# Gated attention and feed-forward layers with routed top-two experts

A Trainium2 kernel in Tile, and a series of changes to it. Each change is traced through the code, then its result is given.

The eight token tiles `x[t]` stay in SBUF, and each layer adds its result into them, mostly with `add_scaled`. TensorE does projections and transposes into PSUM banks from `bank()`, and `evac` copies banks to SBUF on VectorE and ScalarE in turn, or on ScalarE alone while `shared_copies[0]` is off. For the sparse layers, `Dispatch` sorts the 2048 pairs of token and expert into `NB` = 23 blocks of 128 places, and `invert` finds for each place the token row to gather and the row of `rows_out` to write. `experts` runs `load`, `up`, `turn_round` and `down` one step apart, with gathers and scatters issued from GpSimd, and `collect` adds the rows back. Tile orders all accesses by tile and slot, except that the scatters of one layer are exempted from waiting for each other by `declare_no_dep`.

## The inputs

The reference program's inputs, by name, type and shape:

~~~text
x: float32 [4, 256, 256]
ctx_512: float32 [4, 256, 64]
g_xattn: float32 [4]
g_ffn: float32 [4]
L0_xattn_W_k: float32 [64, 64]
L0_xattn_b_k: float32 [64]
L0_xattn_ln_gamma: float32 [256]
L0_xattn_ln_beta: float32 [256]
L0_ffn_gate_w: float32 [256, 8]
L0_ffn_gate_b: float32 [8]
L0_ffn_expert_w: float32 [8, 256, 256]
L0_ffn_expert_b: float32 [8, 256]
L1_xattn_Wq: float32 [256, 256]
L1_xattn_Wkv_expand: float32 [512, 64]
L1_xattn_Wout: float32 [256, 256]
L1_ffn_w_gate: float32 [1024, 256]
L1_ffn_w_up: float32 [1024, 256]
L1_ffn_w_down: float32 [256, 1024]
L2_xattn_Wq: float32 [64, 64]
L2_xattn_Wk: float32 [64, 64]
L2_xattn_gamma_raw: float32 []
L2_ffn_w12: float32 [8, 256, 256]
L2_ffn_w3: float32 [8, 256, 128]
L2_ffn_router_w: float32 [8, 256]
L2_ffn_expert_bias: float32 [8]
L2_ffn_sw1: float32 [1024, 256]
L2_ffn_sw2: float32 [1024, 256]
L2_ffn_sw3: float32 [256, 1024]
L3_ffn_W_router: float32 [8, 256]
L3_ffn_W_sgate: float32 [1, 256]
L3_ffn_Ws_gate_up: float32 [256, 1408]
L3_ffn_Ws_down: float32 [704, 256]
L3_ffn_We_gate_up: float32 [8, 256, 352]
L3_ffn_We_down: float32 [8, 176, 256]
~~~

## The kernel

This version passes the check below. Parts that the changes do not touch are left out, as marked.

~~~python
from contextlib import ExitStack, contextmanager
import numpy as np
import concourse.bass as bass
import concourse.tile as tile
from concourse import mybir
from concourse._compat import with_exitstack
from concourse.masks import make_identity
F32 = mybir.dt.float32
BF16 = mybir.dt.bfloat16
U32 = mybir.dt.uint32
AF = mybir.ActivationFunctionType
ALU = mybir.AluOpType
AX = mybir.AxisListType
PSUM = bass.MemoryType.PSUM
ACT = mybir.EngineType.Activation
P = 128
B, S, D, C = 4, 256, 256, 64
NT = B * S // P
HT = NT // 2
TH = HT * P
KC = D // P
E = 8
# ... lines 23 to 30 left out
ROUND = 12582912.0
NEG = -1.0e30
LOWEST = -3.0e38
# ... lines 34 to 38 left out
CW_END = CW_V1 + H1 * D1
CHUNKS2S = [P] * (SH2 // P)
CHUNKS3S = [min(P, SH3 - c) for c in range(0, SH3, P)]
NB = (2 * B * S + E * (P - 1)) // P
@with_exitstack
def flamingo(ctx: ExitStack, tc: tile.TileContext, a: dict, out: bass.AP):
    nc = tc.nc
    const = ctx.enter_context(tc.tile_pool(name="const", bufs=1))
    wpool = ctx.enter_context(tc.tile_pool(name="wpool", bufs=10))
    xtp = ctx.enter_context(tc.tile_pool(name="xtp", bufs=2))
    xnp = ctx.enter_context(tc.tile_pool(name="xnp", bufs=10))
    tmp = ctx.enter_context(tc.tile_pool(name="tmp", bufs=4))
    small = ctx.enter_context(tc.tile_pool(name="small", bufs=4))
    pools = {}
    @contextmanager
    def psum(stage, singles, doubles):
        with ExitStack() as both:
            for n, bufs in ((1, singles), (2, doubles)):
                if bufs:
                    pools[n] = both.enter_context(
                        tc.tile_pool(name=f"ps{n}_{stage}", bufs=bufs, space=PSUM, reuse_waits="tile")
                    )
            yield
    def bank(dtype=F32):
        return pools[1].tile([P, 512 if dtype == F32 else 1024], dtype, tag="b1", name="b1")
    def banks():
        return pools[2].tile([P, 2, 512], F32, tag="b2", name="b2")
    stage = ctx.enter_context(ExitStack())
    stage.enter_context(psum("l01", 8, 0))
    def sm(shape, name, dtype=F32):
        return small.tile([P, *shape], dtype, tag=name, name=name)
    def t512(name):
        return tmp.tile([P, 512], F32, tag="t512", name=name)
    turn, shared_copies = [0], [True]
    def evac(dst, src):
        turn[0] ^= 1
        if turn[0] and shared_copies[0]:
            nc.vector.tensor_copy(dst, src)
        else:
            nc.scalar.copy(dst, src)
    def weights(src, width):
        w = wpool.tile([P, 1024], F32, tag="w", name="w")
        nc.sync.dma_start(w[:, :width], src)
        return w
    in_l1 = ctx.enter_context(ExitStack())
    l1 = in_l1.enter_context(tc.tile_pool(name="l1", bufs=1))
    until_l1 = ctx.enter_context(ExitStack())
    kv1 = until_l1.enter_context(tc.tile_pool(name="kv1", bufs=1))
    va = kv1.tile([P, NT, H1, 32], F32, tag="va1", name="va1")
    nc.gpsimd.memset(va[:, :, :, D1 + 1 :], 0.0)
    nc.gpsimd.memset(va[:, :, :, D1 : D1 + 1], 1.0)
    ctxT = const.tile([P, 2, S], F32, tag="ctxT", name="ctxT")
    nc.scalar.dma_start(ctxT, a["ctxT"])
    cw = const.tile([P, CW_END], F32, tag="cw", name="cw")
    nc.scalar.dma_start(cw[:, :CW_K1], a["cw"][:, :CW_K1])
    bk = const.tile([P, C + 1], F32, tag="bk", name="bk")
# ... lines 95 to 97 left out
    for t in range(NT):
        xt = const.tile([P, D], F32, tag=f"x{t}", name=f"x{t}")
        nc.sync.dma_start(xt, xv[t])
        x.append(xt)
    rows = const.tile([P, 2, D], F32, tag="rows", name="rows")
    nc.sync.dma_start(rows[:, 0, :], a["ln_gamma"].partition_broadcast(P))
    nc.sync.dma_start(rows[:, 1, :], a["ln_beta"].partition_broadcast(P))
    gates = const.tile([P, 2, 4], F32, tag="gates", name="gates")
    nc.sync.dma_start(gates[:, 0, :], a["g_xattn"].partition_broadcast(P))
    nc.sync.dma_start(gates[:, 1, :], a["g_ffn"].partition_broadcast(P))
    gam = const.tile([P, 1], F32, tag="gam", name="gam")
    nc.sync.dma_start(gam, a["gamma_raw"].partition_broadcast(P))
    nc.sync.dma_start(cw[:, CW_K1:], a["cw"][:, CW_K1:])
    router = const.tile([P, KC, 3 * E + 1], F32, tag="router", name="router")
    nc.sync.dma_start(router, a["router"])
    rbias = const.tile([P, 2, E], F32, tag="rbias", name="rbias")
    nc.sync.dma_start(rbias[:, 0, :], a["gate_b"].partition_broadcast(P))
    nc.sync.dma_start(rbias[:, 1, :], a["expert_bias"].partition_broadcast(P))
    ebias = const.tile([16, P], F32, tag="ebias", name="ebias")
# ... lines 117 to 119 left out
    had = const.tile([P, P], F32, tag="had", name="had")
    nc.sync.dma_start(had, a["hadamard"])
    ident = const.tile([P, P], F32, tag="ident", name="ident")
    make_identity(nc, ident)
    ones = const.tile([P, P], F32, tag="ones", name="ones")
    nc.gpsimd.memset(ones, 1.0)
    iota = const.tile([P, E], F32, tag="iota", name="iota")
    nc.gpsimd.iota(iota, [[1, E]], base=0, channel_multiplier=0, allow_small_or_imprecise_dtypes=True)
    neghalf = const.tile([P, HT], F32, tag="neghalf", name="neghalf")
    nc.gpsimd.memset(neghalf, -0.5)
    def gate(kind, layer):
        return gates[:, kind, layer : layer + 1]
# ... lines 132 to 145 left out
    def normalized(h, mv, rstd, shift):
        tiles = []
        for i in range(HT):
            xn = xnp.tile([P, D], F32, tag="xn", name="xn")
            nc.scalar.activation(
                xn, x[h * HT + i], AF.Identity, bias=shift[:, i : i + 1], scale=rstd[:, i : i + 1]
            )
            tiles.append(xn)
        return tiles
    def layernorm(h):
# ... lines 156 to 165 left out
        for i in range(HT):
            xn = xnp.tile([P, D], F32, tag="xn", name="xn")
            nc.vector.tensor_scalar(
                xn, x[h * HT + i], mv[:, i, 0:1], rstd[:, i : i + 1], ALU.subtract, ALU.mult
            )
            tiles.append(xn)
        return tiles
    def transposed(tiles):
        xt = xtp.tile([P, KC, TH], F32, tag="xnT", name="xnT")
        for kc in range(KC):
            pt = bank()
            for i, xn in enumerate(tiles):
                nc.tensor.transpose(pt[:, i * P : (i + 1) * P], xn[:, kc * P : (kc + 1) * P], ident)
            evac(xt[:, kc, :], pt)
        return xt
    def project(dst, lhs, rhs):
        for kc in range(KC):
            nc.tensor.matmul(dst, lhs(kc), rhs(kc), start=kc == 0, stop=kc == KC - 1)
    def route(xt, c0, n):
        pl = bank()[:, : HT * n].rearrange("p (t e) -> p t e", e=n)
        for i in range(HT):
            project(
                pl[:, i, :], lambda kc: xt[:, kc, i * P : (i + 1) * P], lambda kc: router[:, kc, c0 : c0 + n]
            )
        return pl
    def in_order(engine=mybir.EngineType.PE):
        return tc.manual_schedule(engines={engine})
    def top2(vals, hot):
# ... lines 194 to 199 left out
        nc.vector.tensor_copy(at, i8[:, :, 0:2])
        io = iota.unsqueeze(1).to_broadcast([P, HT, E])
        for n in range(2):
            nc.vector.tensor_tensor(hot[:, n], io, at[:, :, n : n + 1].to_broadcast([P, HT, E]), ALU.is_equal)
    class Dispatch:
        def __init__(self, name, pool, hot, combine, ff, parts):
            self.name, self.pool = name, pool
            mask = self.sm([NT + 1, E], "d_mask", BF16)
            nc.gpsimd.memset(mask[:, NT, :], 0.0)
            nc.vector.tensor_add(mask[:, :NT, :], hot[:, 0], hot[:, 1])
            pr = bank()[:, : (NT + 1) * E].rearrange("p (t e) -> p t e", e=E)
            for t in (NT, *range(NT)):
                r = (t + 1) % (NT + 1)
                nc.tensor.matmul(
                    pr[:, r:, :], onesb, mask[:, t : t + 1, :].to_broadcast([P, NT + 1 - r, E]),
                    start=t == NT, stop=False, skip_group_check=True,
                )
            nc.tensor.matmul(pr, before, mask, start=False, stop=True, skip_group_check=True)
            nb = self.sm([E], "d_nb")
            nc.vector.tensor_scalar(nb, pr[:, NT, :], 1.0 / P, 0.5 - 0.5 / P, ALU.mult, ALU.add)
            nc.vector.tensor_scalar_add(nb, nb, ROUND)
            nc.vector.tensor_scalar(nb, nb, ROUND, None, ALU.subtract)
            before_e = self.sm([E, E], "d_before")
            nc.vector.tensor_mul(before_e, lower, nb.unsqueeze(1).to_broadcast([P, E, E]))
            first = self.sm([E], "d_first")
            nc.vector.tensor_reduce(first, before_e, AX.X, ALU.add)
            end = self.sm([E], "d_end")
            nc.vector.tensor_add(end, first, nb)
            nc.vector.tensor_scalar_mul(first, first, float(P))
            place = self.sm([NT, E], "d_place")
            nc.vector.tensor_tensor(place, pr[:, :NT, :], first.unsqueeze(1).to_broadcast([P, NT, E]), ALU.add)
            pick = self.sm([2, NT, E], "d_pick")
            nc.vector.tensor_mul(pick, hot, place.unsqueeze(1).to_broadcast([P, 2, NT, E]))
            at = self.sm([2, NT], "d_at")
            nc.vector.tensor_reduce(at, pick, AX.X, ALU.add)
            at = at.rearrange("p n t -> p (n t)")
            blk = self.sm([2 * NT], "d_blk")
            nc.vector.tensor_scalar(blk, at, 1.0 / P, 0.5 / P - 0.5, ALU.mult, ALU.add)
            nc.vector.tensor_scalar_add(blk, blk, ROUND)
            nc.vector.tensor_scalar(blk, blk, ROUND, None, ALU.subtract)
            spot = self.sm([2 * NT], "d_spot")
            nc.vector.scalar_tensor_tensor(spot, blk, -float(P), at, ALU.mult, ALU.add)
            ended = self.sm([NB, E], "d_ended")
            nc.vector.tensor_tensor(
                ended, block.unsqueeze(2).to_broadcast([P, NB, E]), end.unsqueeze(1).to_broadcast([P, NB, E]),
                ALU.is_ge,
            )
            of = self.sm([NB], "d_expert")
            nc.vector.tensor_reduce(of, ended, AX.X, ALU.add)
            nc.vector.tensor_scalar(of, of, float(E - 1), float(P), ALU.min, ALU.mult)
            self.of = self.sm([NB], "d_of", U32)
            nc.vector.tensor_copy(self.of, of)
            width = KC * 2 * ff + parts * D
            self.spots = []
            for h in range(2):
                w = pool.tile([P, width], F32, tag="d_w", name="d_w", bufs=6)
                hot_spot = w.bitcast(BF16)[:, : NT * P].rearrange("p (i c) -> p i c", c=P)
                nc.vector.tensor_tensor(
                    hot_spot, spot[:, h * NT : (h + 1) * NT].unsqueeze(2).to_broadcast([P, NT, P]),
                    column.unsqueeze(1).to_broadcast([P, NT, P]), ALU.is_equal,
                )
                self.spots.append(hot_spot)
            w = pool.tile([P, width], F32, tag="d_w", name="d_w", bufs=6).bitcast(BF16)
            in_block = w[:, : 2 * NT * NB].rearrange("p (i c) -> p i c", c=NB)
            nc.vector.tensor_tensor(
                in_block, blk.unsqueeze(2).to_broadcast([P, 2 * NT, NB]),
                block.unsqueeze(1).to_broadcast([P, 2 * NT, NB]), ALU.is_equal,
            )
            self.pairs = w[:, 2 * NT * NB : 8 * NT * NB].rearrange("p (i v c) -> p i v c", v=3, c=NB)
            nc.vector.tensor_tensor(
                self.pairs, in_block.unsqueeze(2).to_broadcast([P, 2 * NT, 3, NB]),
                pair.unsqueeze(3).to_broadcast([P, 2 * NT, 3, NB]), ALU.mult,
            )
            nc.vector.tensor_mul(pick, hot, combine.unsqueeze(1).to_broadcast([P, 2, NT, E]))
            self.coef = self.sm([2, NT], "d_coef")
            nc.vector.tensor_reduce(self.coef, pick, AX.X, ALU.add)
        def sm(self, shape, name, dtype=F32):
            return self.pool.tile([P, *shape], dtype, tag=name, name=name, bufs=1)
        def indices(self, ap):
            return bass.IndirectOffsetOnAxis(ap=ap, axis=0)
        def invert(self):
            pr = bank()[:, : 3 * NB]
            for i in range(2 * NT):
                nc.tensor.matmul(
                    pr, self.spots[i // NT][:, i % NT, :], self.pairs[:, i].rearrange("p v c -> p (v c)"),
                    start=i == 0, stop=i == 2 * NT - 1,
                )
            pr = pr.rearrange("p (v c) -> p v c", v=3)
            tok = self.sm([NB], "d_tok")
            nc.vector.tensor_copy(tok, pr[:, 1])
            nc.vector.scalar_tensor_tensor(tok, pr[:, 0], float(P), tok, ALU.mult, ALU.add)
            self.token = self.sm([NB], "d_token", U32)
            nc.vector.tensor_copy(self.token, tok)
            none = self.sm([NB], "d_none")
            nc.vector.scalar_tensor_tensor(none, pr[:, 2], 0.0, unread, ALU.is_equal, ALU.mult)
            nc.vector.scalar_tensor_tensor(tok, pr[:, 2], float(NT * P), tok, ALU.mult, ALU.add)
            self.to = self.sm([NB], "d_to", U32)
            nc.vector.tensor_add(self.to, tok, none)
        def experts(self, src, ff, parts):
            hs = ff // parts
            state = {}
            def load(n):
                w = self.pool.tile([P, KC * 2 * ff + parts * D], F32, tag="d_w", name="d_w", bufs=6)
                first = nc.values_load(
                    self.of[0:1, n : n + 1], engines=[mybir.EngineType.SP], min_val=0, max_val=(E - 1) * P,
                    skip_runtime_bounds_check_because="the number of experts is clamped to E - 1 above",
                )
                nc.sync.dma_start(w, src[bass.ds(first, P), :])
                xb = self.pool.tile([P, D], F32, tag="d_x", name="d_x", bufs=6)
                nc.gpsimd.indirect_dma_start(
                    out=xb, out_offset=None, in_=rows_in, in_offset=self.indices(self.token[:, n : n + 1])
                )
                pt = bank()[:, :D]
                for kc in range(KC):
                    nc.tensor.transpose(pt[:, kc * P : (kc + 1) * P], xb[:, kc * P : (kc + 1) * P], ident)
                xbT = self.pool.tile([P, KC, P], F32, tag="d_xT", name="d_xT", bufs=3)
                evac(xbT.rearrange("p k t -> p (k t)"), pt)
                state[n] = w, xbT
            def up(n):
                w, xbT = state[n]
                pg = bank()[:, : 2 * ff]
                project(pg, lambda kc: xbT[:, kc, :], lambda kc: w[:, kc * 2 * ff : (kc + 1) * 2 * ff])
                hb = self.pool.tile([P, ff], F32, tag="d_h", name="d_h", bufs=3)
                nc.scalar.activation(hb, pg[:, :ff], AF.Silu)
                nc.vector.tensor_mul(hb, hb, pg[:, ff:])
                state[n] = w, hb
            def turn_round(n):
                w, hb = state[n]
                pt = bank()[:, : parts * P]
                for c in range(parts):
                    nc.tensor.transpose(pt[:hs, c * P : (c + 1) * P], hb[:, c * hs : (c + 1) * hs], ident)
                hbT = self.pool.tile([P, parts * P], F32, tag="d_hT", name="d_hT", bufs=3)
                evac(hbT[:hs], pt[:hs])
                state[n] = w, hbT
            def down(n):
                w, hbT = state.pop(n)
                po = bank()[:, :D]
                for c in range(parts):
                    c0 = KC * 2 * ff + c * D
                    nc.tensor.matmul(
                        po, hbT[:hs, c * P : (c + 1) * P], w[:hs, c0 : c0 + D], start=c == 0, stop=c == parts - 1
                    )
                y = self.pool.tile([P, D], F32, tag="d_y", name="d_y", bufs=5)
                evac(y, po)
                sent = nc.gpsimd.indirect_dma_start(
                    out=rows_out, out_offset=self.indices(self.to[:, n : n + 1]), in_=y, in_offset=None
                )
                if n:
                    tc.declare_no_dep(sent.ins, group=self.name, reason="all pairs have rows of their own")
                tc.add_to_no_dep_group(self.name, sent.ins)
            for step in range(NB + 3):
                for lag, piece in enumerate((load, up, turn_round, down)):
                    if 0 <= step - lag < NB:
                        piece(step - lag)
        def collect(self):
            rows = rows_out[: 3 * NT * P].rearrange("(n t p) d -> n t p d", t=NT, p=P)
            for t in range(NT):
                y = self.pool.tile([P, 2, D], F32, tag="d_yt", name="d_yt", bufs=3)
                nc.sync.dma_start(y, rows[1:, t].rearrange("n p d -> p n d"))
                for n in range(2):
                    add_scaled(t, y[:, n], self.coef[:, n, t : t + 1])
                yield
    def add_scaled(t, val, scale):
        nc.vector.scalar_tensor_tensor(x[t], val, scale, x[t], ALU.mult, ALU.add)
    by_exp = [False]
    def swiglu(dst, w, hs, xt):
        pg = [bank(), bank()]
        for side in range(2):
            project(
                pg[side][:hs],
                lambda kc: w[:, (side * KC + kc) * hs : (side * KC + kc + 1) * hs],
                lambda kc: xt[:, kc, :],
            )
        sil = t512("sil")
        if by_exp[0]:
            nc.scalar.activation(sil[:hs, :], pg[0][:hs], AF.Exp, scale=-1.0)
            nc.vector.tensor_scalar_add(sil[:hs, :], sil[:hs, :], 1.0)
            nc.vector.reciprocal(sil[:hs, :], sil[:hs, :])
            nc.vector.tensor_mul(sil[:hs, :], pg[0][:hs], sil[:hs, :])
        else:
            nc.scalar.activation(sil[:hs, :], pg[0][:hs], AF.Silu)
        nc.vector.tensor_mul(dst, pg[1][:hs], sil[:hs, :])
    def shared_weights(name, sizes):
        return [(weights(a[name + "_s"][j, :, : 4 * hs + D], 4 * hs + D), hs) for j, hs in enumerate(sizes)]
    class Sparse:
        def __init__(self, hid, name, sizes, router, scale, ff, parts):
            self.hid, self.name, self.router, self.scale = hid, name, router, scale
            self.ff, self.parts = ff, parts
            self.ws = shared_weights(name, sizes)
            self.hot = hid.tile([P, 2, NT, E], F32, tag="hot", name="hot")
            self.combine = hid.tile([P, NT, E], F32, tag="combine", name="combine")
            self.pieces = []
        def turn(self, h, tiles):
            xt = transposed(tiles)
            for i, xn in enumerate(tiles):
                t = h * HT + i
                nc.sync.dma_start(rows_in[t * P : (t + 1) * P, :], xn)
            self.pieces.append(self.shared(h, xt))
            return xt
        def choose(self, h, xt):
            half = slice(h * HT, (h + 1) * HT)
            self.router(h, xt, self.hot[:, :, half], self.combine[:, half])
        def shared(self, h, xt):
            ws = self.ws
            hT = self.hid.tile([P, SH2 // P, TH], F32, tag="hT", name="hT")
            for j, (w, hs) in enumerate(ws):
                swiglu(hT[:hs, j, :], w, hs, xt)
                yield
            for i in range(HT):
                po = bank()[:, :D]
                for j, (w, hs) in enumerate(ws):
                    nc.tensor.matmul(
                        po, hT[:hs, j, i * P : (i + 1) * P], w[:hs, 4 * hs : 4 * hs + D],
                        start=j == 0, stop=j == len(ws) - 1,
                    )
                add_scaled(h * HT + i, po, self.scale(h, i))
                yield
        def work(self, h, n):
            for _ in range(n):
                next(self.pieces[h])
        def dispatch(self, pool):
            self.disp = Dispatch(self.name, pool, self.hot, self.combine, self.ff, self.parts)
        def left(self):
            for h in range(2):
                yield from self.pieces[h]
        def experts(self):
            self.disp.experts(a[self.name + "_r"], self.ff, self.parts)
    until_l1.enter_context(in_order())
    graph = const.tile([P, NT, S], F32, tag="graph", name="graph")
    gsim = kv1.tile([P, NT, S], F32, tag="gsim", name="gsim")
    def graph_projections(qkT2):
        for side, c0 in enumerate((CW_Q2, CW_K2)):
            pk = bank()
            for i in range(2):
                nc.tensor.matmul(
                    pk[half(i), :], cw[half(i), c0 : c0 + C], ctxT[half(i)].rearrange("c h s -> c (h s)"),
                    start=True, stop=True,
                )
            evac(qkT2[:, side].rearrange("c h s -> c (h s)"), pk)
# ... lines 439 to 449 left out
    def graph_rounds():
        for t in range(NT):
            left = gsim[:, t, :]
            for k in range(0, TOPK2, 8):
                m8 = sm([8], "g_m8")
                nc.vector.max(out=m8, in_=left)
                if k + 8 < TOPK2:
                    work = kv1.tile([P, S], F32, tag="g_work", name="g_work", bufs=3)
# ... lines 458 to 461 left out
            nc.vector.scalar_tensor_tensor(
                graph[:, t, :], gsim[:, t, :], m8[:, last : last + 1], graph[:, t, :], ALU.is_ge, ALU.mult
            )
            yield
    rounds = graph_rounds()
    def graph_rows(n):
        for _ in range(n):
            next(rounds, None)
# ... lines 470 to 479 left out
    kT = kv1.tile([P, 4, B * S], F32, tag="kT1", name="kT1")
    def half(i):
        return slice(C * i, C * (i + 1))
    def keys1(j):
# ... lines 484 to 490 left out
        for i in range(2):
            src = pk[i].rearrange("p (h s) -> p h s", h=2)
            if i:
                nc.vector.tensor_scalar(dst[:, :, i, :], src, bk[:, C : C + 1], None, ALU.add)
            else:
                nc.scalar.activation(dst[:, :, i, :], src, AF.Identity, bias=bk[:, C : C + 1])
# ... lines 497 to 505 left out
    wq1 = [l1.tile([P, 2 * FF1], BF16, tag=f"wq1_{n}", name=f"wq1_{n}") for n in range(3)]
    mw = l1.tile([P, 3], F32, tag="mw", name="mw")
    rmw = l1.tile([P, 3], F32, tag="rmw", name="rmw")
    wsums = [sm([2], "w_sum") for _ in range(3)]
    def ternary_sum(n):
        wsum = wsums[n]
        for j in range(2):
            nc.scalar.activation(
                wq1[n][:, j * FF1 : (j + 1) * FF1], raw[n][j], AF.Abs, accum_out=wsum[:, j : j + 1]
            )
    def ternary_mean(n):
        pw = bank()[:, :2]
        nc.tensor.matmul(pw, ones, wsums[n], start=True, stop=True)
        m, r = mw[:, n : n + 1], rmw[:, n : n + 1]
        nc.vector.tensor_reduce(m, pw, AX.X, ALU.add)
        nc.vector.tensor_scalar(m, m, 1.0 / (FF1 * D), 1e-5, ALU.mult, ALU.max)
        nc.vector.reciprocal(r, m)
    def ternary_scale(n):
        for w in raw[n]:
            nc.scalar.activation(w, w, AF.Copy, bias=ROUND, scale=rmw[:, n : n + 1])
    def ternary_clip(n):
        for w in raw[n]:
            nc.vector.tensor_scalar(w, w, ROUND - 1.0, ROUND + 1.0, ALU.max, ALU.min)
    def ternary_round(n):
        for j, w in enumerate(raw[n]):
            nc.scalar.activation(wq1[n][:, j * FF1 : (j + 1) * FF1], w, AF.Copy, bias=-ROUND)
# ... lines 532 to 544 left out
    with tc.tile_pool(name="l0a", bufs=1) as lp:
# ... lines 546 to 559 left out
        kvn = lp.tile([P, 2, 2, 2, C], F32, tag="kvn", name="kvn")
        for i in range(2):
            nc.vector.tensor_tensor(
                kvn[:, :, i], pn[i].rearrange("p (h j) c -> p h j c", h=2),
                bk[:, :C].unsqueeze(1).unsqueeze(1).to_broadcast([P, 2, 2, C]), ALU.add,
            )
        xt = transposed(tiles0)
        mean = lp.tile([P, 2], F32, tag="kvmean", name="kvmean")
        nc.vector.tensor_reduce(mean, pk.rearrange("c (h s) -> c h s", h=2), AX.X, ALU.add)
        nc.vector.tensor_scalar_mul(mean, mean, -1.0 / S)
        keys = lp.tile([P, 2, 2, S], F32, tag="keys0", name="keys0")
        for h in range(2):
            nc.vector.tensor_scalar(keys[:, 0, h, :], pk[:, h * S : (h + 1) * S], mean[:, h : h + 1], None, ALU.add)
        nc.vector.tensor_mul(keys[:, 1], keys[:, 0], rows[:, 0:1, :].to_broadcast([P, 2, S]))
        def out_of(h, xt):
            po = bank()[:, :S]
# ... lines 576 to 602 left out
        def factors(square):
            ve = sm([HT], "s0_ve")
            nc.vector.tensor_scalar(ve, square, 1.0 / (S * 256.0), 1e-6, ALU.mult, ALU.add)
            rstd = sm([HT], "s0_rstd")
            nc.gpsimd.tensor_tensor(rstd, ve, neghalf, ALU.pow)
            return rstd
        def softmax0(pss, rstd, between=lambda: None):
            nc.vector.tensor_scalar_mul(rstd, rstd, 1.0 / 16.0)
            sim = lp.tile([P, HT, S], F32, tag="sim", name="sim", bufs=2)
            nmax = sm([HT], "s0_max")
            ssum = sm([HT], "s0_sum")
            for i in range(HT):
                nc.vector.scalar_tensor_tensor(
                    sim[:, i, :], pss[i // 2][:, i % 2, :], rstd[:, i : i + 1], rows[:, 1, :], ALU.mult, ALU.add
                )
                if i % 2:
# ... lines 619 to 628 left out
        def add0(h, sim, ssum):
            rec = sm([HT], "s0_rec")
            nc.vector.reciprocal(rec, ssum)
            nc.vector.tensor_scalar_mul(rec, rec, gate(0, 0))
            for i in range(HT):
                add_scaled(h * HT + i, sim[:, i, :], rec[:, i : i + 1])
        stats1 = statistics(1)
        eb_parts = tc.dram_tile([3, E * D], BF16, name="eb_parts")
        for n in range(3):
            eb_n = const.tile([16, P], BF16, tag=f"eb_{n}", name=f"eb_{n}")
# ... lines 639 to 642 left out
        eb = const.tile([P, 2 * D], BF16, tag="eb", name="eb")
# ... lines 644 to 651 left out
        qkT2 = lp.tile([P, 2, 2, S], F32, tag="qkT2", name="qkT2")
# ... lines 653 to 667 left out
    l1a = until_l1.enter_context(tc.tile_pool(name="l1a", bufs=2))
    identb = const.tile([P, P], BF16, tag="identb", name="identb")
    nc.vector.tensor_copy(identb, ident)
    onesb = const.tile([P, P], BF16, tag="onesb", name="onesb")
    nc.gpsimd.memset(onesb, 1.0)
    cmask = const.tile([P, 3, P], BF16, tag="cmask", name="cmask")
    nc.gpsimd.memset(cmask, 0.0)
    for blk in (0, 2):
        nc.gpsimd.affine_select(
            out=cmask[:, blk, :], in_=cmask[:, blk, :], pattern=[[-1, P]], compare_op=ALU.is_ge, fill=NEG,
            base=0, channel_multiplier=1,
        )
    rows_in = tc.dram_tile([NT * P, D], F32, name="rows_in")
    rows_out = tc.dram_tile([(3 * NT + NB) * P, D], F32, name="rows_out")
    column = const.tile([P, P], F32, tag="column", name="column")
    nc.gpsimd.iota(column, [[1, P]], base=0, channel_multiplier=0, allow_small_or_imprecise_dtypes=True)
    pair = const.tile([P, 2 * NT, 3], BF16, tag="pair", name="pair")
    for i, (pattern, base, step) in enumerate(
        (([[0, 2], [1, NT]], 0, 0), ([[0, 2], [0, NT]], 0, 1), ([[1, 2], [0, NT]], 1, 0))
    ):
        nc.gpsimd.iota(
            pair[:, :, i].rearrange("p (n t) -> p n t", n=2), pattern, base=base, channel_multiplier=step,
            allow_small_or_imprecise_dtypes=True,
        )
    before = const.tile([P, P], BF16, tag="before", name="before")
    nc.gpsimd.affine_select(
        out=before, in_=onesb, pattern=[[1, P]], compare_op=ALU.is_ge, fill=0.0, base=-1, channel_multiplier=-1
    )
    lower = const.tile([P, E, E], F32, tag="lower", name="lower")
    nc.gpsimd.memset(lower, 1.0)
    nc.gpsimd.affine_select(
        out=lower, in_=lower, pattern=[[1, E], [-1, E]], compare_op=ALU.is_ge, fill=0.0, base=-1,
        channel_multiplier=0,
    )
    block = const.tile([P, NB], F32, tag="block", name="block")
    nc.gpsimd.iota(block, [[1, NB]], base=0, channel_multiplier=0, allow_small_or_imprecise_dtypes=True)
    unread = const.tile([P, NB], F32, tag="unread", name="unread")
    nc.gpsimd.iota(unread, [[P, NB]], base=3 * NT * P, channel_multiplier=1, allow_small_or_imprecise_dtypes=True)
    in_l0f = until_l1.enter_context(ExitStack())
    l0f = in_l0f.enter_context(tc.tile_pool(name="l0f", bufs=2))
    def dense(i, xt, counts):
        pes = [bank() for _ in range(E // 2)]
        for j, pe in enumerate(pes):
            nc.tensor.matmul(
                pe, onesb[32 * j : 32 * j + 3, :], eb[32 * j : 32 * j + 3, :], start=True, stop=False
            )
        means = []
        for j, pe in enumerate(pes):
            for kc in range(KC):
                nc.tensor.matmul(
                    pe, xt[:, kc, i * P : (i + 1) * P], ws0[j][:, kc * 2 * D : (kc + 1) * 2 * D],
                    start=False, stop=kc == KC - 1,
                )
            if j % 2 == 0:
                re = l0f.tile([P, 4, D], F32, tag="re", name="re", bufs=3)
                means.append(re)
            for e in (2 * j, 2 * j + 1):
                nc.scalar.activation(
                    re[:, e % 4, :], pe[:, (e % 2) * D : (e % 2 + 1) * D], AF.Relu, scale=counts[:, i, e : e + 1]
                )
        return means
    def sum_up(means):
        for re in means:
            for n in (2, 1):
                nc.gpsimd.tensor_add(re[:, :n, :], re[:, :n, :], re[:, n : 2 * n, :])
        nc.gpsimd.tensor_add(means[0][:, 0, :], means[0][:, 0, :], means[1][:, 0, :])
        return means[0][:, 0, :]
    def add_mean(t):
        add_scaled(t, means.pop(t), gate(1, 0))
# ... lines 737 to 751 left out
    def part_of_keys(t):
        keys1(t)
        values1(*divmod(t, 2))
# ... lines 755 to 768 left out
    def choose_and_clip():
        chosen.append(choose(pl))
        ternary_clip(0)
# ... lines 772 to 785 left out
    with ExitStack():
        lp = l1a
        wo = weights(a["l1_wo"], KC * D)
        def row(n):
            return slice(32 * n + D1, 32 * n + D1 + 1)
        def group(n):
            return slice(32 * n, 32 * (n + 1))
        def masked():
            pn = [bank() for _ in range(4)]
            for n in range(4):
                nc.tensor.matmul(
                    pn[n][:, : 3 * P].rearrange("p (a k) -> p a k", a=3)[:, 0::2, :], identb,
                    cmask[:, 0::2, :], start=True, stop=False,
                )
            return pn
        class Maxima:
            def __init__(self, b, xt):
                self.b = b
                tok = slice((b % 2) * S, (b % 2 + 1) * S)
                self.qT = lp.tile([P, 4, S], F32, tag="qT1", name="qT1", bufs=3)
                for j in range(4):
                    pq = bank()[:, :S]
                    project(
                        pq, lambda kc: wq[:, kc * 512 + j * P : kc * 512 + (j + 1) * P],
                        lambda kc: xt[:, kc, tok],
                    )
                    evac(self.qT[:, j, :], pq)
            def score(self, j):
# ... lines 814 to 825 left out
                if j % 2 == 0:
                    self.m3 = lp.tile([P, 2, 4, 3], F32, tag="m31", name="m31")
# ... lines 828 to 832 left out
                if j % 2:
                    m3 = self.m3
                    self.max = lp.tile([P, 2, 4, 2], F32, tag="max1", name="max1")
                    to = [self.max[:, qt].rearrange("p n j -> p j n") for qt in range(2)]
                    nc.vector.tensor_copy(to[0], m3[:, :, :, 0])
                    nc.vector.tensor_tensor(to[1], m3[:, :, :, 1], m3[:, :, :, 2], ALU.min)
            def late(self, j):
                if j % 2 == 0:
# ... lines 841 to 846 left out
                rowsT = lp.tile([8, S], F32, tag="rows1", name="rows1")
# ... lines 848 to 850 left out
        class Sums:
            def __init__(self, b, qT):
                self.b, self.qT = b, qT
                self.att = [lp.tile([P, H1, D1], F32, tag=f"att1_{qt}", name=f"att1_{qt}") for qt in range(2)]
            def score(self, j):
# ... lines 856 to 867 left out
                self.pT = lp.tile([P, 4, 3 * P], F32, tag="pT1", name="pT1")
                for n in range(4):
                    nc.scalar.activation(self.pT[:, n, :], pn[n][:, : 3 * P], AF.Exp, scale=0.25)
                for blk in (0, 2):
                    diagonal = self.pT[:, :, blk * P : (blk + 1) * P]
                    nc.gpsimd.affine_select(
                        out=diagonal, in_=diagonal, pattern=[[0, 4], [1, P]], compare_op=ALU.is_ge, fill=0.0,
                        base=0, channel_multiplier=-1,
                    )
                return self.pT
            def sum(self, j, pT):
# ... lines 879 to 891 left out
                if j % 2:
                    self.oT = lp.tile([P, 2, S], F32, tag="oT1", name="oT1")
                    evac(self.oT, self.acc)
            def late(self, j):
# ... lines 896 to 903 left out
                rec = sm([2, 8, 1], "a1_rec")
                nc.vector.reciprocal(rec, ov[:, :, :, D1 : D1 + 1])
                for qt in range(2):
                    nc.vector.tensor_mul(
# ... lines 908 to 910 left out
            def turn(self):
                self.attT = []
                for qt in range(2):
# ... lines 914 to 919 left out
                    attT = lp.tile([P, D], F32, tag="attT1", name="attT1")
                    evac(attT, pt)
                    self.attT.append(attT)
            def output(self):
                for qt in range(2):
                    attT = self.attT[qt]
                    po = bank()[:, :D]
                    project(
                        po, lambda kc: attT[:, kc * P : (kc + 1) * P], lambda kc: wo[:, kc * D : (kc + 1) * D]
                    )
                    add_scaled(2 * self.b + qt, po, gate(0, 1))
# ... lines 931 to 978 left out
    with tc.tile_pool(name="l1f", bufs=2) as lp:
        gdn = l1.tile([P, 1], F32, tag="gdn", name="gdn")
        nc.vector.tensor_scalar(gdn, mw[:, 2:3], gate(1, 1), 1.0 / 128.0, ALU.mult, ALU.mult)
        had2 = lp.tile([P, 2, 2, P], F32, tag="had2", name="had2", bufs=1)
        nc.gpsimd.tensor_copy(had2[:, 0], had.unsqueeze(1).to_broadcast([P, 2, P]))
        nc.gpsimd.tensor_copy(had2[:, 1, 0], had)
        nc.gpsimd.tensor_scalar_mul(had2[:, 1, 1], had, -1.0)
        class Tile:
            def __init__(self, t, xq, gs, cs):
                self.t, self.xq, self.gs, self.cs = t, xq, gs, cs
            def turn_x(self):
                pt = bank(BF16)
                for kc in range(KC):
                    nc.tensor.transpose(
                        pt[:, kc * P : (kc + 1) * P], self.xq[:, kc * P : (kc + 1) * P], identb
                    )
                self.xqT = lp.tile([P, KC, P], BF16, tag="xqT", name="xqT", bufs=3)
                nc.scalar.copy(self.xqT.rearrange("p k t -> p (k t)"), pt[:, : KC * P])
            def up(self):
                z = lp.tile([P, FF1], F32, tag="z", name="z", bufs=3)
                for c in range(2):
                    pg = []
                    for n in range(2):
                        pg.append(bank())
                        project(
                            pg[n], lambda kc: self.xqT[:, kc, :],
                            lambda kc: wq1[n][:, kc * FF1 + c * 512 : kc * FF1 + (c + 1) * 512],
                        )
                    sil = t512("gs1")
                    nc.scalar.activation(sil, pg[0], AF.Silu, scale=self.gs)
                    nc.vector.tensor_mul(z[:, c * 512 : (c + 1) * 512], pg[1], sil)
                for s in (1, 2):
                    zn = lp.tile([P, FF1], F32, tag="z", name="z", bufs=3)
# ... lines 1012 to 1017 left out
            def turn_z(self):
                self.zT = lp.tile([P, FF1], F32, tag="zT", name="zT")
                for c in range(2):
                    pt = bank()
                    for i in range(4):
                        c0 = (4 * c + i) * P
                        nc.tensor.transpose(pt[:, i * P : (i + 1) * P], self.z[:, c0 : c0 + P], ident)
                    nc.scalar.copy(self.zT[:, c * 512 : (c + 1) * 512], pt)
            def transform(self):
# ... lines 1027 to 1035 left out
                nc.vector.tensor_reduce(hm, pf, AX.XY, ALU.max, apply_absolute_value=True)
                nc.vector.tensor_scalar(hm, hm, self.cs, 1e-5, ALU.mult, ALU.max)
                hs = sm([1], "q_hs")
                nc.vector.reciprocal(hs, hm)
                nc.vector.tensor_scalar(hs, hs, self.cs, 128.0, ALU.mult, ALU.mult)
                work = lp.tile([P, FF1], F32, tag="hwork", name="hwork")
                nc.scalar.activation(work, pf.rearrange("p a c -> p (a c)"), AF.Copy, bias=ROUND, scale=hs)
                self.hq = lp.tile([P, FF1], BF16, tag="hq", name="hq")
# ... lines 1044 to 1046 left out
            def turn_h(self):
                pt = bank(BF16)
                for c in range(FF1 // P):
                    nc.tensor.transpose(
                        pt[:, c * P : (c + 1) * P], self.hq[:, c * P : (c + 1) * P], identb
                    )
                self.hqT = lp.tile([P, FF1], BF16, tag="hqT", name="hqT")
                nc.scalar.copy(self.hqT, pt)
# ... lines 1055 to 1063 left out
        def quantized(h):
# ... lines 1065 to 1079 left out
            for i in range(HT):
                q = lp.tile([P, D], BF16, tag="xq", name="xq", bufs=6)
# ... lines 1082 to 1085 left out
        cg = const.tile([P, 2], F32, tag="cg", name="cg")
# ... lines 1087 to 1133 left out
    hid = ctx.enter_context(tc.tile_pool(name="hid", bufs=1))
    in_l3a = ctx.enter_context(ExitStack())
    l3q = in_l3a.enter_context(tc.tile_pool(name="l3q", bufs=1))
    kT = l3q.tile([P, 2, B * S], F32, tag="kT3", name="kT3")
    qTs = []
    def empty_queries():
        for b in range(len(qTs), len(qTs) + 2):
            qT = l3q.tile([P, 2, G3, S], F32, tag=f"qT3_{b}", name=f"qT3_{b}")
            nc.gpsimd.memset(qT, 0.0)
            qTs.append(qT)
    def router2(h, xt, hot, combine):
        nc.scalar.activation(combine, route(xt, E, E), AF.Sigmoid)
        sel = sm([HT, E], "r_lg")
        nc.vector.tensor_add(sel, combine, rbias[:, 1:2, :].to_broadcast([P, HT, E]))
        top2(sel, hot)
    in_l2f = ctx.enter_context(ExitStack())
    l2f = in_l2f.enter_context(tc.tile_pool(name="l2f", bufs=2))
# ... lines 1151 to 1169 left out
    def row(k):
        return slice(32 * k + D3, 32 * k + D3 + 1)
    def group(k):
        return slice(32 * k, 32 * (k + 1))
    class Maxima:
        def __init__(self, b, xt):
# ... lines 1176 to 1178 left out
            self.max = l3q.tile([P, 2, 2, 4, G3], F32, tag="max3", name="max3", bufs=2)
# ... lines 1180 to 1184 left out
        def score(self, u, k, pn, half):
            ah, qt, g0 = self.units[u]
            nc.tensor.matmul(
                pn[:, half * S : (half + 1) * S], self.qT[group(k), ah, g0 + half, qt * P : (qt + 1) * P],
                kT[group(k), ah, self.b * S : (self.b + 1) * S], start=True, stop=True,
            )
        def reduce(self, u, k, pn):
            ah, qt, g0 = self.units[u]
            nc.vector.tensor_reduce(
                self.max[:, ah, qt, k, g0 : g0 + 2], pn.rearrange("p (g s) -> p g s", g=2),
                AX.X, ALU.max, negate=True,
            )
        def late(self, u):
            ah, qt, g0 = self.units[u]
            if qt and g0:
# ... lines 1200 to 1204 left out
                rowsT = l3q.tile([16, S], F32, tag="rows3", name="rows3", bufs=2)
# ... lines 1206 to 1208 left out
    class Sums:
        def __init__(self, b, qT):
            self.b, self.qT = b, qT
            self.units = [(ah, g0, kt) for ah in range(2) for g0 in (0, 2) for kt in range(2)]
            self.att = [l3a.tile([P, H3, D3], F32, tag=f"att3_{qt}", name=f"att3_{qt}") for qt in range(2)]
            self.pT = {}
        def score(self, u, k, pn):
            ah, g0, kt = self.units[u]
            c = self.b * S + kt * P
            nc.tensor.matmul(
                pn, kT[group(k), ah, c : c + P], self.qT[group(k), ah, g0 : g0 + 2, :], start=True, stop=True
            )
        def reduce(self, u, k, pn):
            if u not in self.pT:
                self.pT[u] = l3a.tile([P, 4, 2 * S], F32, tag="pT3", name="pT3", bufs=3)
            nc.scalar.activation(self.pT[u][:, k, :], pn, AF.Exp, scale=D3**-0.5)
        def sum(self, u):
# ... lines 1226 to 1234 left out
            if kt:
                self.oT = l3a.tile([P, 2, S], F32, tag="oT3", name="oT3")
# ... lines 1237 to 1285 left out
    def scale3(h, i):
        return sgate[:, h * HT + i : h * HT + i + 1]
    STEPS = 8 * (B + 1)
# ... lines 1289 to 1339 left out
    l3a = in_l3a.enter_context(tc.tile_pool(name="l3a", bufs=2))
    va = l3a.tile([P, NT, KV3, 32], F32, tag="va3", name="va3", bufs=1)
    nc.sync.dma_start(va, a["l3_v"])
    empty_queries()
    sgate = hid.tile([P, NT], F32, tag="sgate", name="sgate")
# ... lines 1345 to 1358 left out
    l3f = ctx.enter_context(tc.tile_pool(name="l3f", bufs=2))
# ... lines 1360 to 1378 left out
def _kc(w):
    n = w.shape[1]
    return w.reshape(KC, P, n).transpose(1, 0, 2).reshape(P, KC * n)
# ... lines 1382 to 1391 left out
def _blocks(up, down):
    n = up.shape[2]
    out = np.zeros((E, P, KC * n + down.shape[1] * D), np.float32)
    out[:, :, : KC * n] = up.reshape(E, KC, P, n).transpose(0, 2, 1, 3).reshape(E, P, KC * n)
    out[:, : down.shape[2], KC * n :] = down.transpose(0, 2, 1, 3).reshape(E, down.shape[2], -1)
    return out.reshape(E * P, -1)
# ... lines 1398 to 1459 left out
def kernel(**inputs):
# ... lines 1461 to 1464 left out
    args = {
        n: nc.dram_tensor(f"in_{n}_dram", v.shape, mybir.dt.from_np(v.dtype), kind="ExternalInput").ap()
        for n, v in arrays.items()
    }
    out = nc.dram_tensor("out_dram", (B, S, D), F32, kind="ExternalOutput").ap()
# ... lines 1470 to 1474 left out
~~~

## The check

Each version is built for the chip and then run in the instruction-level simulator with its race detector on. The run must end, and the outputs must be finite and agree with the reference within bounds. A version can fail by a data race (a PSUM bank conflict among them), a semaphore race, a deadlock, NaN or inf, wrong values, a read of memory that it has not written, or a refusal by the build. The simulator fills memory that was never written with NaN and refuses most reads of bytes that still belong to an earlier tile. Tile gives a tile its slot at its first write; tiles of one tag take their slots in the order in which the code first writes them, while other ready work may be reordered; a deadlock over slots is found when the kernel is built.

## Change 1, to the kernel above

~~~diff
--- before.py
+++ after.py
@@ -290,11 +290,8 @@
             nc.vector.scalar_tensor_tensor(tok, pr[:, 0], float(P), tok, ALU.mult, ALU.add)
             self.token = self.sm([NB], "d_token", U32)
             nc.vector.tensor_copy(self.token, tok)
-            none = self.sm([NB], "d_none")
-            nc.vector.scalar_tensor_tensor(none, pr[:, 2], 0.0, unread, ALU.is_equal, ALU.mult)
-            nc.vector.scalar_tensor_tensor(tok, pr[:, 2], float(NT * P), tok, ALU.mult, ALU.add)
             self.to = self.sm([NB], "d_to", U32)
-            nc.vector.tensor_add(self.to, tok, none)
+            nc.vector.scalar_tensor_tensor(self.to, pr[:, 2], float(NT * P), tok, ALU.mult, ALU.add)
         def experts(self, src, ff, parts):
             hs = ff // parts
             state = {}
@@ -305,7 +302,7 @@
                     skip_runtime_bounds_check_because="the number of experts is clamped to E - 1 above",
                 )
                 nc.sync.dma_start(w, src[bass.ds(first, P), :])
-                xb = self.pool.tile([P, D], F32, tag="d_x", name="d_x", bufs=6)
+                xb = self.pool.tile([P, D], F32, tag="d_x", name="d_x", bufs=5)
                 nc.gpsimd.indirect_dma_start(
                     out=xb, out_offset=None, in_=rows_in, in_offset=self.indices(self.token[:, n : n + 1])
                 )
@@ -339,7 +336,7 @@
                     nc.tensor.matmul(
                         po, hbT[:hs, c * P : (c + 1) * P], w[:hs, c0 : c0 + D], start=c == 0, stop=c == parts - 1
                     )
-                y = self.pool.tile([P, D], F32, tag="d_y", name="d_y", bufs=5)
+                y = self.pool.tile([P, D], F32, tag="d_y", name="d_y", bufs=4)
                 evac(y, po)
                 sent = nc.gpsimd.indirect_dma_start(
                     out=rows_out, out_offset=self.indices(self.to[:, n : n + 1]), in_=y, in_offset=None
@@ -352,9 +349,9 @@
                     if 0 <= step - lag < NB:
                         piece(step - lag)
         def collect(self):
-            rows = rows_out[: 3 * NT * P].rearrange("(n t p) d -> n t p d", t=NT, p=P)
+            rows = rows_out.rearrange("(n t p) d -> n t p d", t=NT, p=P)
             for t in range(NT):
-                y = self.pool.tile([P, 2, D], F32, tag="d_yt", name="d_yt", bufs=3)
+                y = self.pool.tile([P, 2, D], F32, tag="d_yt", name="d_yt", bufs=4)
                 nc.sync.dma_start(y, rows[1:, t].rearrange("n p d -> p n d"))
                 for n in range(2):
                     add_scaled(t, y[:, n], self.coef[:, n, t : t + 1])
@@ -374,8 +371,7 @@
         if by_exp[0]:
             nc.scalar.activation(sil[:hs, :], pg[0][:hs], AF.Exp, scale=-1.0)
             nc.vector.tensor_scalar_add(sil[:hs, :], sil[:hs, :], 1.0)
-            nc.vector.reciprocal(sil[:hs, :], sil[:hs, :])
-            nc.vector.tensor_mul(sil[:hs, :], pg[0][:hs], sil[:hs, :])
+            nc.vector.tensor_tensor(sil[:hs, :], pg[0][:hs], sil[:hs, :], ALU.mult)
         else:
             nc.scalar.activation(sil[:hs, :], pg[0][:hs], AF.Silu)
         nc.vector.tensor_mul(dst, pg[1][:hs], sil[:hs, :])
@@ -678,7 +674,7 @@
             base=0, channel_multiplier=1,
         )
     rows_in = tc.dram_tile([NT * P, D], F32, name="rows_in")
-    rows_out = tc.dram_tile([(3 * NT + NB) * P, D], F32, name="rows_out")
+    rows_out = tc.dram_tile([3 * NT * P, D], F32, name="rows_out")
     column = const.tile([P, P], F32, tag="column", name="column")
     nc.gpsimd.iota(column, [[1, P]], base=0, channel_multiplier=0, allow_small_or_imprecise_dtypes=True)
     pair = const.tile([P, 2 * NT, 3], BF16, tag="pair", name="pair")
@@ -701,8 +697,8 @@
     )
     block = const.tile([P, NB], F32, tag="block", name="block")
     nc.gpsimd.iota(block, [[1, NB]], base=0, channel_multiplier=0, allow_small_or_imprecise_dtypes=True)
-    unread = const.tile([P, NB], F32, tag="unread", name="unread")
-    nc.gpsimd.iota(unread, [[P, NB]], base=3 * NT * P, channel_multiplier=1, allow_small_or_imprecise_dtypes=True)
+    part = const.tile([P, 1], F32, tag="part", name="part")
+    nc.gpsimd.iota(part, [[1, 1]], base=0, channel_multiplier=1, allow_small_or_imprecise_dtypes=True)
     in_l0f = until_l1.enter_context(ExitStack())
     l0f = in_l0f.enter_context(tc.tile_pool(name="l0f", bufs=2))
     def dense(i, xt, counts):
~~~

The change shrinks `rows_out` to three groups of rows, drops `none` and `unread` when forming `self.to`, resizes three rotating tags and removes the `reciprocal` from `swiglu`. Two things are to be checked: whether all rows that the scatters grouped by `declare_no_dep` write through `self.to` are distinct, and whether `sil` in the `by_exp` branch holds `pg[0]` times its sigmoid.

`NB` is 23, so there are 23 * 128 = 2944 places for 2048 pairs. For the 896 empty places `invert` sums zeros: `tok` is 0, `pr[:, 2]` is 0, and `self.to` becomes row 0. A block has 128 places, so at least seven blocks write row 0 of `rows_out`. `declare_no_dep` drops the waits between scatters, and the four `d_y` slots order only scatters at least four blocks apart. Seven blocks spaced by four span 25, more than 23, so two of them write row 0 unordered. The Trainium skill's page on DMA says that sharing a queue does not order writes. This is a data race on `rows_out`. It would not change the outputs, because `collect` reads only `rows[1:]`.

In the `by_exp` branch `sil` becomes `pg[0]` times 1 + exp(-`pg[0]`), where a quotient is needed. That second fault would show only when outputs are compared after the run; the race stops the run first.

Verdict: it fails with a data race.

Result: the version failed with a data race.

~~~text
RaceCondition: Single-core race (core 0)
WRITE(rows_out_507) without proper synchronization with prior op WRITE(rows_out_507) that updates DMASW2_49 to 32, but this WRITE only waited on DMASW2_49 >= 16. Both are SDMA packets (numbered per (queue, engine) ring, over the whole run, in the order their producers registered them): prior is packets on SWDGE queue 0 (qPoolDynamic) engines 8,9,10,11,12,13,14,15 (#10 on engine 0); current is packets on SWDGE queue 0 (qPoolDynamic) engines 0,1,2,3,4,5,6,7,8,9,10,11,12,13,14,15 (#16 on engine 0): the two DMAs spray these bytes over their engines differently (or the simulator does not know which [cut]
[cut]
~~~

## Change 2, to the kernel above

~~~diff
--- before.py
+++ after.py
@@ -305,7 +305,7 @@
                     skip_runtime_bounds_check_because="the number of experts is clamped to E - 1 above",
                 )
                 nc.sync.dma_start(w, src[bass.ds(first, P), :])
-                xb = self.pool.tile([P, D], F32, tag="d_x", name="d_x", bufs=6)
+                xb = self.pool.tile([P, D], F32, tag="d_x", name="d_x", bufs=5)
                 nc.gpsimd.indirect_dma_start(
                     out=xb, out_offset=None, in_=rows_in, in_offset=self.indices(self.token[:, n : n + 1])
                 )
@@ -339,7 +339,7 @@
                     nc.tensor.matmul(
                         po, hbT[:hs, c * P : (c + 1) * P], w[:hs, c0 : c0 + D], start=c == 0, stop=c == parts - 1
                     )
-                y = self.pool.tile([P, D], F32, tag="d_y", name="d_y", bufs=5)
+                y = self.pool.tile([P, D], F32, tag="d_y", name="d_y", bufs=4)
                 evac(y, po)
                 sent = nc.gpsimd.indirect_dma_start(
                     out=rows_out, out_offset=self.indices(self.to[:, n : n + 1]), in_=y, in_offset=None
@@ -354,7 +354,7 @@
         def collect(self):
             rows = rows_out[: 3 * NT * P].rearrange("(n t p) d -> n t p d", t=NT, p=P)
             for t in range(NT):
-                y = self.pool.tile([P, 2, D], F32, tag="d_yt", name="d_yt", bufs=3)
+                y = self.pool.tile([P, 2, D], F32, tag="d_yt", name="d_yt", bufs=4)
                 nc.sync.dma_start(y, rows[1:, t].rearrange("n p d -> p n d"))
                 for n in range(2):
                     add_scaled(t, y[:, n], self.coef[:, n, t : t + 1])
~~~

The change gives `d_x` five slots instead of six, `d_y` four instead of five, and `d_yt` four instead of three. Two things are to be checked: whether the pool with the three new slot counts still fits in SBUF, and whether the `evac` that refills a `d_y` slot waits for the earlier scatter from it, `declare_no_dep` notwithstanding.

A `d_x` or `d_y` slot is [P, D] in F32, 1024 bytes per partition, and a `d_yt` slot is [P, 2, D], 2048 bytes. All three tags come from `self.pool`. The kernel holds 6 + 5 + 3 * 2 = 17 KiB for them, and the changed code holds 5 + 4 + 4 * 2 = 17 KiB. The pool keeps its size, so it fits where it fitted.

`evac(y, po)` writes a `d_y` tile and the scatter reads it through `in_=y`. Tile frees a slot when all accesses of its tile are done, the scatter included. The group `self.name` receives only `sent.ins`, so it lifts waits among scatters into `rows_out`; the `evac` is no member and keeps its wait. The fifth `evac(y, po)` is in `down(4)` at step 7, and the first scatter was issued in `down(0)` at step 3, needing nothing from later steps.

The sixth gather likewise waits for the transposes of `load(0)`, five steps back. Data and slot order both hold.

Verdict: it passes the check.

Result: the version passed the check.

## Change 3, to the kernel above

~~~diff
--- before.py
+++ after.py
@@ -305,7 +305,7 @@
                     skip_runtime_bounds_check_because="the number of experts is clamped to E - 1 above",
                 )
                 nc.sync.dma_start(w, src[bass.ds(first, P), :])
-                xb = self.pool.tile([P, D], F32, tag="d_x", name="d_x", bufs=6)
+                xb = self.pool.tile([P, D], F32, tag="d_x", name="d_x", bufs=5)
                 nc.gpsimd.indirect_dma_start(
                     out=xb, out_offset=None, in_=rows_in, in_offset=self.indices(self.token[:, n : n + 1])
                 )
~~~

The change lowers the slots of the gathered token tile `d_x` in `load` from six to five. Two things are to be checked: whether the gather that refills a `d_x` slot waits for both transposes of the tile that held it, and whether the transposes that free a slot come, in the order of `experts`, before any work that needs the sixth `xb`.

The gather in `load(n)` writes `xb`, and the loop over `KC` = 2 reads its two halves with `nc.tensor.transpose`. After that `state[n]` carries `w, xbT`, so `xb` itself goes no further. Tile frees a slot only when every access of its tile is done, so with five slots the gather of block 5 waits for both transposes of block 0. The old rows are not overwritten while TensorE reads them.

`experts` calls `load(0)` at step 0 and `load(5)` at step 5, and both transposes of block 0 stand inside `load(0)`. They need the gather of block 0, `ident` and a PSUM bank. The bank is emptied by the `evac` into `xbT`, whose tag `d_xT` has three slots; its fourth tile, at step 3, needs the `project` of `up(0)` from step 1. Every wait points to earlier code and none to the sixth `xb`, so no circle over slots arises. The pool also shrinks by 1 KiB per partition.

Verdict: it passes the check.

Result: the version passed the check.

## Change 4, to the kernel above

~~~diff
--- before.py
+++ after.py
@@ -339,7 +339,7 @@
                     nc.tensor.matmul(
                         po, hbT[:hs, c * P : (c + 1) * P], w[:hs, c0 : c0 + D], start=c == 0, stop=c == parts - 1
                     )
-                y = self.pool.tile([P, D], F32, tag="d_y", name="d_y", bufs=5)
+                y = self.pool.tile([P, D], F32, tag="d_y", name="d_y", bufs=4)
                 evac(y, po)
                 sent = nc.gpsimd.indirect_dma_start(
                     out=rows_out, out_offset=self.indices(self.to[:, n : n + 1]), in_=y, in_offset=None
~~~

The change lowers the slots of the expert output tile `d_y` in `down` from five to four. Two things are to be checked: whether the `evac` into a reused `d_y` slot still waits for the scatter that reads it, given `declare_no_dep` on `sent.ins`, and whether that scatter can always finish without work queued behind the fifth `y`.

In `down(n)`, `evac(y, po)` fills the tile and the scatter reads it as `in_=y`. Tile releases the slot after all accesses of that tile, so the scatter must have completed. `add_to_no_dep_group(self.name, sent.ins)` puts only scatters into the group, and the stated reason concerns their rows in `rows_out`. The `evac` belongs to no group, so the one for block 4 waits for the scatter of block 0 before it overwrites the slot.

`down(0)` stands at step 3 and `down(4)` at step 7. The scatter of block 0 needs its own `y`, the column of `self.to` that `invert` made before `experts`, and earlier accesses of `rows_out`. Its `y` needs `hbT` from `turn_round(0)` at step 2 and `w` from `load(0)` at step 0. The gathers issued before it, for blocks 0 to 3, take four of the six `d_x` slots. Each wait reaches back in the code, for every later block as well, so four slots suffice and no circle forms.

Verdict: it passes the check.

Result: the version passed the check.

## Change 5, on top of change 2

~~~diff
--- before.py
+++ after.py
@@ -290,11 +290,8 @@
             nc.vector.scalar_tensor_tensor(tok, pr[:, 0], float(P), tok, ALU.mult, ALU.add)
             self.token = self.sm([NB], "d_token", U32)
             nc.vector.tensor_copy(self.token, tok)
-            none = self.sm([NB], "d_none")
-            nc.vector.scalar_tensor_tensor(none, pr[:, 2], 0.0, unread, ALU.is_equal, ALU.mult)
-            nc.vector.scalar_tensor_tensor(tok, pr[:, 2], float(NT * P), tok, ALU.mult, ALU.add)
             self.to = self.sm([NB], "d_to", U32)
-            nc.vector.tensor_add(self.to, tok, none)
+            nc.vector.scalar_tensor_tensor(self.to, pr[:, 2], float(NT * P), tok, ALU.mult, ALU.add)
         def experts(self, src, ff, parts):
             hs = ff // parts
             state = {}
@@ -305,7 +302,7 @@
                     skip_runtime_bounds_check_because="the number of experts is clamped to E - 1 above",
                 )
                 nc.sync.dma_start(w, src[bass.ds(first, P), :])
-                xb = self.pool.tile([P, D], F32, tag="d_x", name="d_x", bufs=5)
+                xb = self.pool.tile([P, D], F32, tag="d_x", name="d_x", bufs=6)
                 nc.gpsimd.indirect_dma_start(
                     out=xb, out_offset=None, in_=rows_in, in_offset=self.indices(self.token[:, n : n + 1])
                 )
@@ -352,7 +349,7 @@
                     if 0 <= step - lag < NB:
                         piece(step - lag)
         def collect(self):
-            rows = rows_out[: 3 * NT * P].rearrange("(n t p) d -> n t p d", t=NT, p=P)
+            rows = rows_out.rearrange("(n t p) d -> n t p d", t=NT, p=P)
             for t in range(NT):
                 y = self.pool.tile([P, 2, D], F32, tag="d_yt", name="d_yt", bufs=4)
                 nc.sync.dma_start(y, rows[1:, t].rearrange("n p d -> p n d"))
@@ -678,7 +675,7 @@
             base=0, channel_multiplier=1,
         )
     rows_in = tc.dram_tile([NT * P, D], F32, name="rows_in")
-    rows_out = tc.dram_tile([(3 * NT + NB) * P, D], F32, name="rows_out")
+    rows_out = tc.dram_tile([3 * NT * P, D], F32, name="rows_out")
     column = const.tile([P, P], F32, tag="column", name="column")
     nc.gpsimd.iota(column, [[1, P]], base=0, channel_multiplier=0, allow_small_or_imprecise_dtypes=True)
     pair = const.tile([P, 2 * NT, 3], BF16, tag="pair", name="pair")
@@ -701,8 +698,8 @@
     )
     block = const.tile([P, NB], F32, tag="block", name="block")
     nc.gpsimd.iota(block, [[1, NB]], base=0, channel_multiplier=0, allow_small_or_imprecise_dtypes=True)
-    unread = const.tile([P, NB], F32, tag="unread", name="unread")
-    nc.gpsimd.iota(unread, [[P, NB]], base=3 * NT * P, channel_multiplier=1, allow_small_or_imprecise_dtypes=True)
+    part = const.tile([P, 1], F32, tag="part", name="part")
+    nc.gpsimd.iota(part, [[1, 1]], base=0, channel_multiplier=1, allow_small_or_imprecise_dtypes=True)
     in_l0f = until_l1.enter_context(ExitStack())
     l0f = in_l0f.enter_context(tc.tile_pool(name="l0f", bufs=2))
     def dense(i, xt, counts):
~~~

The change computes `self.to` without `none` and `unread`, cuts `rows_out` to three groups of rows, replaces `unread` by `part` and gives `d_x` six slots. Two things are to be checked: whether block places that hold no token write only rows that `collect` never reads, and whether the scatters grouped by `declare_no_dep` all write rows of their own.

A place without a pair gets zeros in all three parts of `pr`. Then `tok` is 0 * 128 + 0, and `self.to` is 0 * 1024 + 0, row 0 of `rows_out`. `collect` splits the 3072 rows into three groups of 1024 and loads `rows[1:]`, rows 1024 to 3071. So empty places write only a row that is never read, and the first place holds.

The 23 blocks have 2944 places and there are 2048 pairs, which leaves 896 empty places. At 128 places a block, at least seven scatters write row 0. The group drops the waits between them, and the reuse of four `d_y` slots orders only scatters at least four blocks apart. Seven blocks so spaced would span 25 blocks, more than the 23 there are, so two unordered scatters hit row 0. The Trainium skill's page on DMA says that only a wait on completion orders two DMAs, not their shared queue. These writes to `rows_out` race. On a chip the outputs would be unharmed, since row 0 is unread.

Verdict: it fails with a data race.

Result: the version failed with a data race.

~~~text
RaceCondition: Single-core race (core 0)
WRITE(rows_out_507) without proper synchronization with prior op WRITE(rows_out_507) that updates DMASW3_49 to 32, but this WRITE only waited on DMASW3_49 >= 16. Both are SDMA packets (numbered per (queue, engine) ring, over the whole run, in the order their producers registered them): prior is packets on SWDGE queue 0 (qPoolDynamic) engines 8,9,10,11,12,13,14,15 (#11 on engine 0); current is packets on SWDGE queue 0 (qPoolDynamic) engines 0,1,2,3,4,5,6,7,8,9,10,11,12,13,14,15 (#17 on engine 0): the two DMAs spray these bytes over their engines differently (or the simulator does not know which [cut]
[cut]
~~~
